# A change to a kernel

A Trainium2 kernel in raw Bass. Each change is traced through the code before it is run; then its result is given, and at the end why.

## The inputs

From the reference program:

~~~python
kernel_name = 'mk_lm_tower_d1_tok_ids256_r4_776507'
~~~

The reference program's inputs, by name, type and shape:

~~~text
x: int32 [8, 2048]
L0_tok_ple_table: float32 [32000, 512]
L0_attn_Wq_comp: float32 [64, 64]
L0_attn_Wkv_comp: float32 [64, 64]
L0_attn_Wqc: float32 [64, 48]
L0_attn_Wqr: float32 [64, 16]
L0_attn_Wkc: float32 [64, 48]
L0_attn_Wkr: float32 [64, 16]
L0_attn_Wv: float32 [64, 64]
L0_ffn_route_id: int32 [64]
L0_ffn_Wi: float32 [128, 64]
L0_ffn_bi: float32 [128]
L0_ffn_Wr: float32 [2, 16, 128, 128]
L0_ffn_br: float32 [2, 16, 128]
L0_ffn_Ws: float32 [2, 1, 128, 128]
L0_ffn_bs: float32 [2, 1, 128]
L0_ffn_Wo: float32 [64, 128]
L0_ffn_bo: float32 [64]
~~~

## The kernel

This version passes the check below.

~~~python
from contextlib import ExitStack
import concourse.bass as bass
import numpy as np
from concourse import mybir
from concourse.alu_op_type import AluOpType as ALU
ACT = mybir.ActivationFunctionType
AX = mybir.AxisListType
F32 = mybir.dt.float32
F32R = mybir.dt.float32r
BF16 = mybir.dt.bfloat16
I32 = mybir.dt.int32
P = 128
D = 64
BATCH, SEQ = 8, 2048
VOCAB, HIDDEN = 32000, 512
SLICE = 3
ROPE = 16
HID, N_LAYERS, N_EXPERTS = 128, 2, 16
ROUTED = BATCH * SEQ // 64
EPS = 1e-5
TILES = SEQ // P
QB = 512
BLOCKS = SEQ // QB
TPB = QB // P
EW = N_LAYERS * HID + N_LAYERS
WOW = 96
NEG = -1e30
def attention_chunks():
    chunks = []
    for i in range(BLOCKS):
        for kt in range(0, TPB * i, 2):
            chunks.append((i, [(kt, 0, QB, 0, ""), (kt + 1, 0, QB, QB, "")]))
        k = TPB * i
        chunks.append((i, [(k, 0, 512, 0, "edge"), (k + 1, 128, 384, 512, "edge")]))
        chunks.append((i, [(k + 2, 256, 256, 0, "edge"), (k + 3, 256, 256, 256, "full+edge")]))
    return chunks
CHUNKS = attention_chunks()
NS = len(CHUNKS)
LAST = [max(n for n, ch in enumerate(CHUNKS) if ch[0] == i) for i in range(BLOCKS)]
PBUF = 3
LAG = 2
def max_pieces():
    return [(t, g) for t in range(TILES) for g in range(t // TPB + 1)]
PIECES = max_pieces()
NM = len(PIECES)
T_EVENTS = sorted(
    [(3 * c + 4, 0, "xT", c) for c in range(BLOCKS)]
    + [(3 * c + 5, 0, "proj", c) for c in range(BLOCKS)]
    + [(3 * c + 7, 1, "kT", c) for c in range(BLOCKS)]
    + [(3 * c + 8, 1, "qT", c) for c in range(BLOCKS)]
    + [(s, 1, "mT", c) for c, s in enumerate((12, 16, NS + 2, NS + 10))]
)
NT = len(T_EVENTS)
T_ORDER = [(k, c) for _, _, _, k, c in sorted((s % NS, pt, s >= NS, k, c) for s, pt, k, c in T_EVENTS)]
T_TAIL = [(k, c) for s, _, k, c in T_EVENTS if s >= NS]
MAX_AT = {10: 2, 11: 2, 12: 1, 13: 2, 14: 2, 15: 3}
MAX_AT.update({s: 2 for s in range(16, NS + 10)})
F_EVENTS = sorted(
    [(h // 2, h % 2, "attn", i) for i, h in enumerate((8, 16, 38, 4))]
    + [((h + 2 * j) // 2, h % 2, k, c) for c, h in enumerate((18, 21, 28, 31))
       for j, k in enumerate(("x2T", "in", "mlp0", "mlp1", "out"))])
NF = len(F_EVENTS)
NF0 = 3
F_ORD = {(k, c): n for n, (_, _, k, c) in enumerate(F_EVENTS)}
F_ORD0 = {("attn", i): i for i in range(3)}
def tower_kernel(nc, ids, table, consts, rope, small, wi, wo, wr, ws, brt, bst, bi, bo, route, out):
    table_rows = table.rearrange("v (s d) -> (v s) d", d=D)
    out_v = out.rearrange("b (t p) d -> b p t d", p=P)
    with ExitStack() as ctx:
        def sb(name, shape, dt=F32):
            return ctx.enter_context(nc.sbuf_tensor(name, shape, dt))
        def bank(name, n=1):
            return ctx.enter_context(nc.psum_tensor(name, [P, 512 * n], F32))
        def sem(name):
            return ctx.enter_context(nc.semaphore(name))
        ident = sb("ident", [P, P])[:, :]
        conb = sb("conb", [P, 4 * P], BF16)
        identb, full_edge, edge, edge_q = conb[:, 0:P], conb[:, P:3 * P], conb[:, 2 * P:3 * P], conb[:, 3 * P:4 * P]
        rope_sb = sb("rope_sb", [P, 2, TILES, 2, ROPE])
        wqk = sb("wqk", [P, P])
        wv = sb("wv", [P, P])
        wi_sb = sb("wi_sb", [P, HID])
        wi_h = sb("wi_h", [P, HID], F32R)
        wi_l = sb("wi_l", [P, HID], F32R)
        wo_sb = sb("wo_sb", [P, WOW])
        experts = sb("experts", [P, N_EXPERTS + 1, EW])
        bi_sb = sb("bi_sb", [P, 1])
        bo_sb = sb("bo_sb", [P, D])
        route_i = sb("route_i", [1, 64], I32)
        route_f = sb("route_f", [1, 3, 64])
        route_e = sb("route_e", [1, 64], I32)
        rows_all = sb("rows_all", [P, P + TILES], I32)
        rows_now = sb("rows_now", [P, TILES], I32)
        gate = sb("gate", [P, 1])
        lnc = sb("lnc", [P, 3])
        G = [sb(f"G{n}", [P, TILES, D]) for n in range(2)]
        xn = [sb(f"xn{n}", [P, TILES, D]) for n in range(2)]
        stat = [sb(f"stat{n}", [P, 6, TILES]) for n in range(2)]
        Xs = [sb(f"Xs{n}", [P, TILES, P], F32R) for n in range(2)]
        XT = sb("XT", [P, QB])
        QK = sb("QK", [P, TPB, P])
        rt = sb("rt", [P, 2, TPB, 2, ROPE])
        QKs = sb("QKs", [P, TPB, 4 * D], F32R)
        QT = sb("QT", [P, QB], F32R)
        K1 = [sb(f"K1{n}", [P, SEQ], F32R) for n in range(2)]
        K2 = [sb(f"K2{n}", [P, SEQ], F32R) for n in range(2)]
        Q1 = [sb(f"Q1{n}", [P, SEQ], F32R) for n in range(2)]
        Q2 = [sb(f"Q2{n}", [P, SEQ], F32R) for n in range(2)]
        pm = [sb(f"pm{n}", [P, TPB, BLOCKS]) for n in range(2)]
        nm = [sb(f"nm{n}", [P, TPB]) for n in range(2)]
        mrow = sb("mrow", [TPB, P], F32R)
        prob_h = [sb(f"prob_h{n}", [P, 1024], F32R) for n in range(PBUF)]
        prob_l = [sb(f"prob_l{n}", [P, 1024], F32R) for n in range(PBUF)]
        prob = [sb(f"prob{n}", [P, 1024]) for n in range(2)]
        con = prob[0][:, 0:3 * P]
        sm = prob[1][0:D, 0:448]
        smc = prob[1][0:D, QB:QB + P]
        ids_i = prob[0][:, 3 * P:4 * P].bitcast(I32)
        ids_f = prob[0][:, 4 * P:6 * P].rearrange("p (n t) -> p n t", n=2)
        YS = sb("YS", [P, QB])
        rec = sb("rec", [P, TPB])
        att = sb("att", [P, TPB, D])
        H1 = [sb(f"H1{n}", [P, TILES, D]) for n in range(2)]
        H1b = sb("H1b", [P, TILES, D])
        X2s = sb("X2s", [P, TILES, P], F32R)
        X2T = sb("X2T", [P, QB], F32R)
        hid = [sb(f"hid{n}", [P, QB]) for n in range(3)]
        wexp = [sb(f"wexp{n}", [P, 2, EW]) for n in range(2)]
        O = [sb(f"O{n}", [P, TPB, D]) for n in range(2)]
        S = [bank(f"S{n}", 2) for n in range(2)]
        Y = bank("Y")
        M = bank("M")
        T = bank("T")
        F = bank("F")
        ids_in = sem("ids_in")
        load = sem("load")
        load2 = sem("load2")
        ready = sem("ready")
        folded = sem("folded")
        rows_ready = sem("rows_ready")
        gathered = sem("gathered")
        hres_in = sem("hres_in")
        ln_sum = [sem(f"ln_sum{n}") for n in range(2)]
        ln_xc = [sem(f"ln_xc{n}") for n in range(2)]
        ln_var = [sem(f"ln_var{n}") for n in range(2)]
        ln_sq = [sem(f"ln_sq{n}") for n in range(2)]
        ln_x = [sem(f"ln_x{n}") for n in range(2)]
        ln_h = [sem(f"ln_h{n}") for n in range(2)]
        ln_l = [sem(f"ln_l{n}") for n in range(2)]
        ones_in = sem("ones_in")
        turned = sem("turned")
        roped = sem("roped")
        split = sem("split")
        dup = [sem(f"dup{n}") for n in range(2)]
        mrow_in = sem("mrow_in")
        nm_ready = sem("nm_ready")
        s_full = sem("s_full")
        ph_ready, p_ready = sem("ph_ready"), sem("p_ready")
        pl_dve, pl_pool = sem("pl_dve"), sem("pl_pool")
        p_used = sem("p_used")
        y_free = sem("y_free")
        m_full, m_free = sem("m_full"), sem("m_free")
        t_full, t_free = sem("t_full"), sem("t_free")
        f_full, f_free = sem("f_full"), sem("f_free")
        h1_done = sem("h1_done")
        h1b_ready = sem("h1b_ready")
        w_in = [sem(f"w_in{n}") for n in range(2)]
        out_dma = [sem(f"out_dma{n}") for n in range(2)]
        def due(n):
            return not isinstance(n, int) or n > 0
        def t_at(k, c, b):
            tail = (k, c) in T_TAIL
            if isinstance(b, int) and b == 0 and not tail:
                return [o for o in T_ORDER if o not in T_TAIL].index((k, c))
            n = T_ORDER.index((k, c))
            if isinstance(b, int) and b == BATCH - 1 and tail:
                n = T_TAIL.index((k, c))
            return NT * (b + tail) - len(T_TAIL) + n
        def f_at(k, c, it):
            if isinstance(it, int) and it == 0:
                return F_ORD0[k, c]
            n = F_ORD[k, c]
            if isinstance(it, int) and it == BATCH and k != "attn":
                n -= sum(1 for i in range(3) if F_ORD["attn", i] < n)
            return NF * it + (NF0 - NF) + n
        def piece_at(step, tail):
            s = step + NS * tail
            if s not in MAX_AT:
                return []
            first = sum(n for x, n in MAX_AT.items() if x < s)
            return list(range(first, first + MAX_AT[s]))
        def lagging(b, par, s, lag):
            return (b, par, s - lag) if s >= lag else (b - 1, 1 - par, s - lag + NS)
        def exists(b):
            return not isinstance(b, int) or 0 <= b < BATCH
        def cut(s):
            _, parts = CHUNKS[s]
            width = parts[-1][3] + parts[-1][2]
            return width, width * 11 // 16
        def iteration(step_of, b, par):
            for s in range(NS):
                step_of(b, par, s)
        def run(eng, prologue, step_of):
            prologue()
            for b in (-2, -1, 0):
                iteration(step_of, b, b % 2)
            with eng.Fori(0, 3) as j:
                iteration(step_of, j * 2 + 1, 1)
                iteration(step_of, j * 2 + 2, 0)
            for b in (7, 8):
                iteration(step_of, b, b % 2)
        def on(b):
            if not isinstance(b, int):
                return True, True, True, True
            return 0 <= b < BATCH, 0 < b <= BATCH, -1 <= b < BATCH - 1, b < BATCH - 2
        block = ctx.enter_context(nc.Block())
        @block.sync
        def _(sp):
            def prologue():
                sp.dma_start(ids_i, ids).then_inc(ids_in, 16)
                sp.dma_start(ident, consts[:, 0:P]).then_inc(load, 16)
                sp.dma_start(con, consts[:, P:4 * P]).then_inc(load, 16)
                sp.dma_start(sm, small).then_inc(load, 16)
                sp.dma_start(rope_sb[:, :, :, :, :], rope).then_inc(load, 16)
                sp.dma_start(wi_sb[:, :], wi).then_inc(load, 16)
                sp.dma_start(route_i[:, :], route).then_inc(load2, 16)
                sp.dma_start(bi_sb[:, :], bi).then_inc(load2, 16)
                sp.dma_start(bo_sb[:, :], bo).then_inc(load2, 16)
                sp.dma_start(experts[:, N_EXPERTS, 0:2 * HID], ws).then_inc(load2, 16)
                sp.dma_start(experts[:, N_EXPERTS, 2 * HID:EW], bst).then_inc(load2, 16)
                sp.dma_start(experts[:, 0:N_EXPERTS, 0:2 * HID], wr).then_inc(load2, 16)
                sp.dma_start(experts[:, 0:N_EXPERTS, 2 * HID:EW], brt).then_inc(load2, 16)
                sp.wait_ge(ready, 1)
                sp.dma_start(wo_sb[:, 0:D], wo).then_inc(load2, 16)
            def step(b, par, s):
                attends, before, prepares, _ = on(b)
                if s == 0 and isinstance(b, int) and b == 0:
                    sp.wait_ge(ready, 4)
                if s == 13 and prepares:
                    if isinstance(b, int):
                        sp.wait_ge(gathered, 256 * (b + 2))
                    if due(b):
                        sp.wait_ge(h1b_ready, b)
                    sp.dma_start(H1[1 - par][:, :, :], G[1 - par][:, :, :]).then_inc(hres_in, 16)
                for (ev, _, k, c) in T_EVENTS:
                    if ev == s and prepares:
                        nb = b + 1
                        cols = slice(QB * c, QB * c + QB)
                        if k == "kT":
                            sp.wait_ge(t_free, t_at("kT", c, nb) + 1)
                            sp.dma_start(K2[1 - par][0:D, cols].bitcast(F32),
                                         K1[1 - par][0:D, cols].bitcast(F32)).then_inc(dup[c % 2], 16)
                        if k == "qT":
                            sp.wait_ge(t_free, t_at("qT", c, nb) + 1)
                            for dst, src in ((Q1[1 - par][0:D, cols], QT[D:P, :]), (Q1[1 - par][D:P, cols], QT[D:P, :]),
                                             (Q2[1 - par][0:D, cols], QT[0:D, :])):
                                sp.dma_start(dst.bitcast(F32), src.bitcast(F32)).then_inc(dup[c % 2], 16)
                    tail = ev - NS == s and attends
                    if (ev == s and prepares or tail) and k == "mT":
                        nb, q = (b, par) if tail else (b + 1, 1 - par)
                        sp.wait_ge(t_free, t_at("mT", c, nb) + 1)
                        sp.dma_start(Q2[q][D:D + 1, QB * c:QB * c + QB].bitcast(F32),
                                     mrow[:, :].bitcast(F32)).then_inc(mrow_in, 16)
                for (ev, _, k, c) in F_EVENTS:
                    if k == "x2T" and s == ev - 2 and before:
                        if c >= 2:
                            sp.wait_ge(f_free, f_at("mlp1", c - 2, b) + 1)
                        for r in range(2):
                            e = sp.value_load(route_e[0:1, bass.ds(8 * (b - 1) + 2 * c + r, 1)],
                                              min_val=0, max_val=N_EXPERTS)
                            sp.dma_start(wexp[c % 2][:, r, :], experts[:, bass.ds(e, 1), :].rearrange(
                                "p a n -> p (a n)")).then_inc(w_in[c % 2], 16)
                    if k == "out" and s == ev and before:
                        sp.wait_ge(f_free, f_at("out", c, b) + 1)
                        sp.dma_start(out_v[bass.ds(b - 1, 1), :, TPB * c:TPB * c + TPB, :].rearrange(
                            "a p t d -> (a p) t d"), O[c % 2][:, :, :]).then_inc(out_dma[c % 2], 16)
            run(sp, prologue, step)
            for n in range(2):
                sp.wait_ge(out_dma[n], 16 * (2 * BATCH + 1))
        @block.gpsimd
        def _(pool):
            def prologue():
                nc.gpsimd.memset(gate[:, :], 0.0)
                for n, x in enumerate((1.0 / D, EPS, -0.5)):
                    nc.gpsimd.memset(lnc[:, n:n + 1], x)
                nc.gpsimd.drain()
            def centre(n, src):
                p, st = nc.gpsimd, stat[n]
                p.tensor_tensor(st[:, 1, :], st[:, 0, :], lnc[:, 0:1].broadcast_to([P, TILES]), ALU.mult)
                p.drain()
                p.tensor_tensor(xn[n][:, :, :], src, st[:, 1, :].unsqueeze(2).broadcast_to([P, TILES, D]),
                                ALU.subtract).then_inc(ln_xc[n], 1)
            def normalise(n):
                p, st = nc.gpsimd, stat[n]
                for row, op in ((2, ALU.mult), (3, ALU.add), (4, ALU.pow)):
                    p.tensor_tensor(st[:, row + 1, :], st[:, row, :],
                                    lnc[:, row - 2:row - 1].broadcast_to([P, TILES]), op)
                    p.drain()
                p.tensor_tensor(xn[n][:, :, :], xn[n][:, :, :],
                                st[:, 5, :].unsqueeze(2).broadcast_to([P, TILES, D]), ALU.mult).then_inc(ln_x[n], 1)
            def low_part(n, xs):
                nc.gpsimd.tensor_tensor(xs[:, :, D:P], xn[n][:, :, :], xs[:, :, 0:D].bitcast(F32),
                                        ALU.subtract).then_inc(ln_l[n], 1)
            def step(b, par, s):
                attends, before, prepares, looks = on(b)
                lb, _, ls = lagging(b, par, s, 1)
                if exists(lb):
                    width, w = cut(ls)
                    pool.wait_ge(p_ready, NS * lb + ls + 1)
                    nc.gpsimd.tensor_tensor(prob_l[ls % PBUF][:, w:width], prob[ls % 2][:, w:width],
                                            prob_h[ls % PBUF][:, w:width].bitcast(F32),
                                            ALU.subtract).then_inc(pl_pool, 1)
                if s == 2 and prepares:
                    pool.wait_ge(ln_h[0], b + 2)
                    low_part(0, Xs[1 - par])
                if s == 7 and before:
                    pool.wait_ge(ln_h[1], b)
                    low_part(1, X2s)
                if s == 17 and looks:
                    pool.wait_ge(ln_sum[0], b + 3)
                    centre(0, G[par][:, :, :])
                if s == 19 and looks:
                    pool.wait_ge(ln_var[0], b + 3)
                    normalise(0)
                for (ev, _, k, c) in T_EVENTS:
                    if k == "proj" and ev == s and prepares:
                        nb = b + 1
                        pool.wait_ge(t_free, t_at("proj", c, nb) + 1)
                        r = QK[:, :, :].rearrange("p t (a d) -> p t a d", a=2)[:, :, :, D - ROPE:D]
                        cos, sin = (rope_sb[:, n, TPB * c:TPB * c + TPB] for n in range(2))
                        for half in range(2):
                            nc.gpsimd.tensor_tensor(rt[:, 1, :, :, half::2], r[:, :, :, 1 - half::2],
                                                    sin[:, :, :, half::2], ALU.mult)
                        nc.gpsimd.tensor_tensor(rt[:, 0], r, cos, ALU.mult).then_inc(turned, 1)
                        pool.wait_ge(turned, 4 * nb + c + 1)
                        nc.gpsimd.tensor_tensor(r, rt[:, 0], rt[:, 1], ALU.add).then_inc(roped, 1)
                if s == 2 and before:
                    pool.wait_ge(ln_sum[1], b)
                    centre(1, H1[1 - par][:, :, :])
                if s == 5 and before:
                    pool.wait_ge(ln_var[1], b)
                    normalise(1)
                if s == 1 and looks:
                    pool.wait_ge(rows_ready, b + 3)
                    if due(16 * (b + 1)):
                        pool.wait_ge(hres_in, 16 * (b + 1))
                    nc.gpsimd.tensor_tensor(gate[:, :], gate[:, :], gate[:, :], ALU.mult)
                if 1 <= s <= TILES and looks:
                    nc.gpsimd.indirect_dma_start(
                        out=G[par][:, s - 1, :], out_offset=None, in_=table_rows,
                        in_offset=bass.IndirectOffsetOnAxis(ap=rows_now[:, s - 1:s], axis=0),
                    ).then_inc(gathered, 16)
                if s == 12 and before:
                    pool.wait_ge(h1_done, 4 * b)
                    if not isinstance(b, int) or b > 1:
                        pool.wait_ge(f_free, f_at("out", 3, b - 1) + 1)
                    nc.gpsimd.tensor_tensor(H1b[:, :, :], H1[1 - par][:, :, :],
                                            bo_sb[:, :].unsqueeze(1).broadcast_to([P, TILES, D]),
                                            ALU.add).then_inc(h1b_ready, 1)
            run(pool, prologue, step)
        @block.scalar
        def _(act):
            def prologue():
                pass
            def relu(dst, src, bias):
                return nc.scalar.activation(dst, src, ACT.Relu, bias=bias)
            def step(b, par, s):
                attends, before, prepares, looks = on(b)
                if attends:
                    n = NS * b + s
                    i, parts = CHUNKS[s]
                    width = parts[-1][3] + parts[-1][2]
                    act.wait_ge(s_full, n + 1)
                    same = [m for m in range(NS) if m % PBUF == s % PBUF]
                    used = NS * b + s - PBUF + 1 if s >= PBUF else NS * (b - 1) + same[-1] + 1
                    if due(used):
                        act.wait_ge(p_used, used)
                    nc.scalar.activation(prob_h[s % PBUF][:, 0:width], S[s % 2][:, 0:width],
                                         ACT.Exp).then_inc(ph_ready, 1)
                for point in range(2):
                    if point == 1 and attends:
                        if due(n - 1):
                            act.wait_ge(pl_dve, n - 1)
                            act.wait_ge(pl_pool, n - 1)
                        nc.scalar.activation(prob[s % 2][:, 0:width], S[s % 2][:, 0:width],
                                             ACT.Exp).then_inc(p_ready, 1)
                    lb, _, ls = lagging(b, par, s, LAG)
                    if point == 1 and exists(lb) and ls in LAST:
                        act.wait_ge(p_used, NS * lb + ls + 1)
                        nc.scalar.activation(YS[:, :], Y[:, :], ACT.Copy).then_inc(y_free, 1)
                    for (ev, pt, k, c) in T_EVENTS:
                        tail = ev - NS == s and attends
                        if pt != point or not (ev == s and prepares or tail):
                            continue
                        nb, q = (b, par) if tail else (b + 1, 1 - par)
                        act.wait_ge(t_full, t_at(k, c, nb) + 1)
                        cols = slice(QB * c, QB * c + QB)
                        if k == "xT":
                            ins = nc.scalar.activation(XT[:, :], T[:, :], ACT.Copy)
                        if k == "proj":
                            ins = nc.scalar.activation(QK[:, :, :].rearrange("p t n -> p (t n)"), T[:, :], ACT.Copy)
                        if k == "kT":
                            ins = nc.scalar.activation(K1[q][:, cols], T[:, :], ACT.Copy)
                        if k == "qT":
                            if due(64 * (2 * nb + (c + 1) // 2)):
                                act.wait_ge(dup[(c + 1) % 2], 64 * (2 * nb + (c + 1) // 2))
                            ins = nc.scalar.activation(QT[:, :], T[:, :], ACT.Copy)
                        if k == "mT":
                            if due(16 * (4 * nb + c)):
                                act.wait_ge(mrow_in, 16 * (4 * nb + c))
                            ins = nc.scalar.activation(mrow[:, :], T[0:TPB, 0:P], ACT.Copy, scale=-1.0)
                        ins.then_inc(t_free, 1)
                    for (ev, pt, k, c) in F_EVENTS:
                        if pt != point or ev != s or not before or k in ("attn", "out"):
                            continue
                        act.wait_ge(f_full, f_at(k, c, b) + 1)
                        if k == "x2T":
                            ins = nc.scalar.activation(X2T[:, :], F[:, :], ACT.Copy)
                        if k == "in":
                            ins = relu(hid[0][:, :], F[:, :], bi_sb[:, 0:1])
                        if k in ("mlp0", "mlp1"):
                            layer = int(k[3])
                            for r in range(2):
                                ins = relu(hid[layer + 1][:, ROUTED * r:ROUTED * r + ROUTED],
                                           F[:, ROUTED * r:ROUTED * r + ROUTED],
                                           wexp[c % 2][:, r, 2 * HID + layer:2 * HID + layer + 1])
                        ins.then_inc(f_free, 1)
                if s == 2 and prepares:
                    act.wait_ge(ln_x[0], b + 2)
                    if due(NS * b):
                        act.wait_ge(p_used, NS * b)
                    nc.scalar.activation(Xs[1 - par][:, :, 0:D], xn[0][:, :, :], ACT.Copy).then_inc(ln_h[0], 1)
                if s == 3 and before:
                    act.wait_ge(ln_xc[1], b)
                    nc.scalar.activation(xn[0][:, :, :], xn[1][:, :, :], ACT.Square).then_inc(ln_sq[1], 1)
                if s == 6 and before:
                    act.wait_ge(ln_x[1], b)
                    nc.scalar.activation(X2s[:, :, 0:D], xn[1][:, :, :], ACT.Copy).then_inc(ln_h[1], 1)
                if s == 18 and looks:
                    act.wait_ge(ln_xc[0], b + 3)
                    nc.scalar.activation(xn[1][:, :, :], xn[0][:, :, :], ACT.Square).then_inc(ln_sq[0], 1)
            run(act, prologue, step)
        @block.tensor
        def _(pe):
            def prologue():
                pe.wait_ge(load, 16 * 5)
                pe.wait_ge(ready, 2)
                nc.tensor.matmul(T[:, P:P + D], sm[:, 0:P], sm[:, 256:320], start=True, stop=True)
                nc.tensor.matmul(T[:, P + D:2 * P], sm[:, P:2 * P], sm[:, 320:384], start=True, stop=True)
                nc.tensor.matmul(T[:, 2 * P:2 * P + D], smc[:, :], sm[:, 384:448], start=True,
                                 stop=True).then_inc(folded, 1)
                pe.wait_ge(ready, 3)
            def scores(b, par, s):
                n = NS * b + s
                i, parts = CHUNKS[s]
                if due(n - 1):
                    pe.wait_ge(p_ready, n - 1)
                if s == 0:
                    for d in dup:
                        pe.wait_ge(d, 128 * (b + 1))
                    pe.wait_ge(mrow_in, 16 * (4 * b + 2))
                if s == LAST[1] + 1:
                    pe.wait_ge(mrow_in, 16 * (4 * b + 3))
                if s == LAST[2] + 1:
                    pe.wait_ge(mrow_in, 16 * (4 * b + 4))
                for kt, q0, w, col, mask in parts:
                    dst = S[s % 2][:, col:col + w]
                    qs = slice(QB * i + q0, QB * i + q0 + w)
                    ks = slice(P * kt, P * kt + P)
                    nc.tensor.matmul(dst, K1[par][:, ks], Q1[par][:, qs], start=True, stop=False)
                    ins = nc.tensor.matmul(dst, K2[par][:, ks], Q2[par][:, qs], start=False, stop=not mask)
                    if mask == "edge":
                        ins = nc.tensor.matmul(dst[:, 0:P], identb, edge, start=False, stop=True)
                    if mask == "full+edge":
                        ins = nc.tensor.matmul(dst, identb, full_edge, start=False, stop=True)
                ins.then_inc(s_full, 1)
            def values(b, par, s):
                i, parts = CHUNKS[s]
                first = s == 0 or CHUNKS[s - 1][0] != i
                pe.wait_ge(ph_ready, NS * b + s + 1)
                if s == 0:
                    pe.wait_ge(ones_in, b + 1)
                if first:
                    if due(4 * b + i):
                        pe.wait_ge(y_free, 4 * b + i)
                for low in range(2):
                    if low:
                        pe.wait_ge(pl_dve, NS * b + s + 1)
                        pe.wait_ge(pl_pool, NS * b + s + 1)
                    for n, (kt, q0, w, col, _) in enumerate(parts):
                        last = s in LAST and n == len(parts) - 1 and low == 1
                        ins = nc.tensor.matmul(Y[:, q0:q0 + w], Xs[par][:, kt, :],
                                               (prob_l if low else prob_h)[s % PBUF][:, col:col + w],
                                               start=first and n == 0 and low == 0, stop=last)
                ins.then_inc(p_used, 1)
            def turn(k, c, nb, q):
                at = t_at(k, c, nb)
                if due(at):
                    pe.wait_ge(t_free, at)
                for j in range(TPB):
                    t = TPB * c + j
                    dst = T[:, P * j:P * j + P]
                    if k == "xT":
                        if j == 0 and c == 0:
                            pe.wait_ge(ln_l[0], nb + 1)
                        ins = nc.tensor.transpose(dst, Xs[q][:, t, :].bitcast(F32), ident)
                    if k == "proj":
                        if j == 0:
                            pe.wait_ge(t_free, t_at("xT", c, nb) + 1)
                        ins = nc.tensor.matmul(dst, XT[:, P * j:P * j + P], wqk[:, :], start=True, stop=True)
                    if k == "kT":
                        if j == 0:
                            pe.wait_ge(split, 4 * nb + c + 1)
                        ins = nc.tensor.transpose(dst, QKs[:, j, 2 * D:4 * D].bitcast(F32), ident)
                    if k == "qT":
                        ins = nc.tensor.transpose(dst, QKs[:, j, 0:2 * D].bitcast(F32), ident)
                if k == "mT":
                    pe.wait_ge(nm_ready, 4 * nb + c + 1)
                    ins = nc.tensor.transpose(T[0:TPB, 0:P], nm[c % 2][:, :], ident)
                ins.then_inc(t_full, 1)
            def piece(n, nb, q):
                t, g = PIECES[n]
                c = t // TPB
                if t % TPB == 0 and g == 0:
                    pe.wait_ge(dup[c % 2], 64 * (2 * nb + c // 2 + 1))
                if due(NM * nb + n):
                    pe.wait_ge(m_free, NM * nb + n)
                w = min(QB, P * (t + 1) - QB * g)
                last = g == c
                nc_w = max(w, 2 * P)
                ins = nc.tensor.matmul(M[:, 0:nc_w], Q1[q][:, P * t:P * t + P],
                                       K1[q][:, QB * g:QB * g + nc_w], start=True, stop=not last)
                if last:
                    ins = nc.tensor.matmul(M[:, w - P:w], identb, edge_q, start=False, stop=True)
                ins.then_inc(m_full, 1)
            def mlp(k, c, b):
                if due(f_at(k, c, b)):
                    pe.wait_ge(f_free, f_at(k, c, b))
                if k == "attn":
                    pe.wait_ge(y_free, 4 * b + c + 1 if c < 3 else 4 * b)
                    for j in range(TPB):
                        ins = nc.tensor.matmul(F[:, P * j:P * j + P], YS[:, P * j:P * j + P], wv[:, :],
                                               start=True, stop=True)
                if k == "x2T":
                    if c == 0:
                        pe.wait_ge(ln_l[1], b)
                    for j in range(TPB):
                        ins = nc.tensor.transpose(F[:, P * j:P * j + P], X2s[:, TPB * c + j, :].bitcast(F32), ident)
                if k == "in":
                    pe.wait_ge(f_free, f_at("x2T", c, b) + 1)
                    nc.tensor.matmul(F[:, :], wi_h[:, :], X2T[:, :], start=True, stop=False)
                    ins = nc.tensor.matmul(F[:, :], wi_l[:, :], X2T[:, :], start=False, stop=True)
                if k in ("mlp0", "mlp1"):
                    layer = int(k[3])
                    pe.wait_ge(f_free, f_at("in" if layer == 0 else "mlp0", c, b) + 1)
                    if layer == 0:
                        pe.wait_ge(w_in[c % 2], 32 * (2 * (b - 1) + c // 2 + 1))
                    for r in range(2):
                        cols = slice(ROUTED * r, ROUTED * r + ROUTED)
                        ins = nc.tensor.matmul(F[:, cols], wexp[c % 2][:, r, HID * layer:HID * layer + HID],
                                               hid[layer][:, cols], start=True, stop=True)
                if k == "out":
                    pe.wait_ge(f_free, f_at("mlp1", c, b) + 1)
                    for j in range(TPB):
                        ins = nc.tensor.matmul(F[:, P * j:P * j + WOW], hid[2][:, P * j:P * j + P],
                                               wo_sb[:, :], start=True, stop=True)
                ins.then_inc(f_full, 1)
            def step(b, par, s):
                attends, before, prepares, _ = on(b)
                if s == 0 and isinstance(b, int) and b == 0:
                    pe.wait_ge(ready, 4)
                if attends:
                    scores(b, par, s)
                todo = [(n, b + 1, 1 - par) for n in piece_at(s, 0)] if prepares else []
                todo += [(n, b, par) for n in piece_at(s, 1)] if attends else []
                half = (len(todo) + 1) // 2
                for point in range(2):
                    if point == 1:
                        lb, lpar, ls = lagging(b, par, s, LAG)
                        if exists(lb):
                            values(lb, lpar, ls)
                    now = todo[half:] if point else todo[:half]
                    if now:
                        piece(*now.pop(0))
                    for (ev, pt, k, c) in T_EVENTS:
                        if pt == point and ev == s and prepares:
                            turn(k, c, b + 1, 1 - par)
                        if pt == point and ev - NS == s and attends:
                            turn(k, c, b, par)
                    if now:
                        piece(*now.pop(0))
                    for (ev, pt, k, c) in F_EVENTS:
                        if pt == point and ev == s and (attends if k == "attn" and c < 3 else before):
                            mlp(k, c, b)
            run(pe, prologue, step)
        @block.vector
        def _(dve):
            def prologue():
                v = nc.vector
                dve.wait_ge(ids_in, 16)
                v.tensor_copy(ids_f[:, 0, :], ids_i[:, :])
                v.memset(rows_all[:, P:P + TILES].bitcast(F32), 0.0)
                v.drain()
                v.tensor_scalar(ids_f[:, 1, :], ids_f[:, 0, :], 0.0, float(VOCAB), ALU.is_lt, ALU.mult)
                v.drain()
                v.tensor_tensor(ids_f[:, 0, :], ids_f[:, 0, :], ids_f[:, 1, :], ALU.add)
                v.drain()
                v.tensor_scalar(ids_f[:, 0, :], ids_f[:, 0, :], 0.0, float(VOCAB - 1), ALU.max, ALU.min)
                v.drain()
                v.tensor_scalar(rows_all[:, 0:P], ids_f[:, 0, :], float(HIDDEN // D), float(SLICE), ALU.mult, ALU.add)
                v.drain()
                v.tensor_copy(rows_now[:, :], rows_all[:, 0:TILES]).then_inc(rows_ready, 1)
                v.memset(wo_sb[:, :], 0.0).then_inc(ready, 1)
                v.memset(wv[:, :], 0.0)
                dve.wait_ge(load, 16 * 5)
                v.tensor_scalar(smc[:, 0:D], sm[:, P:P + D], sm[:, P + D - 1:P + D], None, ALU.subtract)
                v.drain()
                v.tensor_copy(smc[:, D:P], smc[:, 0:D]).then_inc(ready, 1)
                v.tensor_copy(conb[:, 0:P], ident)
                v.tensor_copy(conb[:, P:4 * P], con)
                v.tensor_copy(wi_h[:, :], wi_sb[:, :])
                v.drain()
                v.tensor_tensor(wi_l[:, :], wi_sb[:, :], wi_h[:, :].bitcast(F32), ALU.subtract)
                dve.wait_ge(folded, 1)
                v.tensor_scalar(wqk[:, 0:D], T[:, P:P + D], D ** -0.5, None, ALU.mult)
                v.tensor_copy(wqk[:, D:P], T[:, P + D:2 * P])
                v.tensor_copy(wv[:, 0:D], T[:, 2 * P:2 * P + D])
                v.tensor_copy(wv[:, D:D + 1], ident[:, D - 1:D]).then_inc(ready, 1)
                for n in range(2):
                    v.memset(O[n][:, :, :], 0.0).then_inc(out_dma[n], 16)
                for q in (K2[0], Q2[0], K2[1], Q2[1]):
                    v.memset(q[D:P, :].bitcast(F32), 0.0)
                v.drain()
                for n in range(2):
                    v.memset(K2[n][D:D + 1, :].bitcast(F32), 1.0)
            def mlp_weights():
                v = nc.vector
                dve.wait_ge(load2, 16 * 8)
                for layer in range(N_LAYERS):
                    w = experts[:, N_EXPERTS, HID * layer:HID * layer + HID]
                    v.tensor_tensor(w, w, ident, ALU.add)
                v.drain()
                v.tensor_tensor(experts[:, 0:N_EXPERTS, :], experts[:, 0:N_EXPERTS, :],
                                experts[:, N_EXPERTS:N_EXPERTS + 1, :].broadcast_to([P, N_EXPERTS, EW]), ALU.add)
                v.tensor_copy(route_f[:, 0], route_i[:, :])
                v.drain()
                v.tensor_scalar(route_f[:, 1], route_f[:, 0], 0.0, None, ALU.is_ge)
                v.tensor_scalar(route_f[:, 2], route_f[:, 0], float(N_EXPERTS - 1), None, ALU.is_le)
                v.drain()
                v.tensor_tensor(route_f[:, 1], route_f[:, 1], route_f[:, 2], ALU.mult)
                v.tensor_scalar(route_f[:, 0], route_f[:, 0], -1.0, float(N_EXPERTS), ALU.max, ALU.min)
                v.drain()
                v.tensor_scalar(route_f[:, 0], route_f[:, 0], float(-N_EXPERTS), None, ALU.add)
                v.drain()
                v.tensor_tensor(route_f[:, 0], route_f[:, 0], route_f[:, 1], ALU.mult)
                v.drain()
                v.tensor_scalar(route_e[:, :], route_f[:, 0], float(N_EXPERTS), None, ALU.add).then_inc(ready, 1)
            def sums(n, which, src):
                nc.vector.tensor_reduce(stat[n][:, 2 * which, :], src, AX.X, ALU.add).then_inc(
                    (ln_sum if which == 0 else ln_var)[n], 1)
            def reduce_piece(n, nb):
                t, g = PIECES[n]
                c = t // TPB
                w = min(QB, P * (t + 1) - QB * g)
                dve.wait_ge(m_full, NM * nb + n + 1)
                nc.vector.tensor_reduce(pm[c % 2][:, t % TPB, g:g + 1], M[:, 0:w], AX.X, ALU.max).then_inc(m_free, 1)
                if t % TPB == TPB - 1 and g == c:
                    nc.vector.drain()
                    nc.vector.tensor_reduce(nm[c % 2][:, :], pm[c % 2][:, :, 0:c + 1], AX.X, ALU.max).then_inc(nm_ready, 1)
                    nc.vector.drain()
            def step(b, par, s):
                v = nc.vector
                attends, before, prepares, looks = on(b)
                if s == 1 and isinstance(b, int) and b == -1:
                    mlp_weights()
                if s == 0 and looks and not (isinstance(b, int) and b == -2):
                    if due(256 * (b + 2)):
                        dve.wait_ge(gathered, 256 * (b + 2))
                    v.tensor_copy(rows_now[:, :], rows_all[:, bass.ds(TILES * (b + 2), TILES)]).then_inc(rows_ready, 1)
                if s == 17 and looks:
                    dve.wait_ge(gathered, 256 * (b + 3))
                    sums(0, 0, G[par][:, :, :])
                if s == 19 and looks:
                    dve.wait_ge(ln_sq[0], b + 3)
                    sums(0, 1, xn[1][:, :, :])
                todo = [(n, b + 1) for n in piece_at(s, 0)] if prepares else []
                todo += [(n, b) for n in piece_at(s, 1)] if attends else []
                half = (len(todo) + 1) // 2
                for point in range(2):
                    for one in (todo[half:] if point else todo[:half]):
                        reduce_piece(*one)
                    lb, _, ls = lagging(b, par, s, 1)
                    if point == 0 and exists(lb):
                        _, w = cut(ls)
                        dve.wait_ge(p_ready, NS * lb + ls + 1)
                        v.tensor_tensor(prob_l[ls % PBUF][:, 0:w], prob[ls % 2][:, 0:w],
                                        prob_h[ls % PBUF][:, 0:w].bitcast(F32),
                                        ALU.subtract).then_inc(pl_dve, 1)
                    for (ev, pt, k, c) in T_EVENTS:
                        if point == 0 or not prepares:
                            continue
                        if k == "proj" and ev + 1 == s:
                            dve.wait_ge(roped, 4 * (b + 1) + c + 1)
                            if c > 0:
                                dve.wait_ge(t_full, t_at("qT", c - 1, b + 1) + 1)
                            v.tensor_copy(QKs[:, :, D:3 * D], QK[:, :, :])
                            v.drain()
                            low = QKs[:, :, :].rearrange("p t (f d) -> p t f d", f=4)[:, :, 0:4:3, :]
                            high = QKs[:, :, D:3 * D].rearrange("p t (a d) -> p t a d", a=2)
                            v.tensor_tensor(low, QK[:, :, :].rearrange("p t (a d) -> p t a d", a=2),
                                            high.bitcast(F32), ALU.subtract).then_inc(split, 1)
                        if k == "qT" and c == 3 and ev == s:
                            dve.wait_ge(t_full, t_at("xT", 3, b + 1) + 1)
                            v.memset(Xs[1 - par][:, :, D - 1:D].bitcast(F32), 1.0)
                            v.memset(Xs[1 - par][:, :, P - 1:P].bitcast(F32), 0.0).then_inc(ones_in, 1)
                    for (ev, pt, k, c) in F_EVENTS:
                        if pt != point or ev != s:
                            continue
                        if k == "attn" and (attends if c < 3 else before):
                            hb, q = (b, par) if c < 3 else (b - 1, 1 - par)
                            tiles = slice(TPB * c, TPB * c + TPB)
                            dve.wait_ge(f_full, f_at(k, c, b) + 1)
                            dve.wait_ge(hres_in, 16 * (hb + 1))
                            f = F[:, :].rearrange("p (t n) -> p t n", n=P)
                            v.reciprocal(rec[:, :].unsqueeze(2), f[:, :, D:D + 1])
                            v.drain()
                            v.tensor_tensor(att[:, :, :], f[:, :, 0:D], rec[:, :].unsqueeze(2).broadcast_to([P, TPB, D]),
                                            ALU.mult).then_inc(f_free, 1)
                            v.drain()
                            v.tensor_tensor(H1[q][:, tiles, :], att[:, :, :], H1[q][:, tiles, :],
                                            ALU.add).then_inc(h1_done, 1)
                        if k == "out" and before:
                            dve.wait_ge(f_full, f_at(k, c, b) + 1)
                            dve.wait_ge(h1b_ready, b)
                            dve.wait_ge(out_dma[c % 2], 16 * (2 * (b - 1) + c // 2 + 1))
                            f = F[:, :].rearrange("p (t n) -> p t n", n=P)
                            v.tensor_tensor(O[c % 2][:, :, :], f[:, :, 0:D], H1b[:, TPB * c:TPB * c + TPB, :],
                                            ALU.add).then_inc(f_free, 1)
                if s == 2 and before:
                    v.drain()
                    sums(1, 0, H1[1 - par][:, :, :])
                if s == 4 and before:
                    dve.wait_ge(ln_sq[1], b)
                    sums(1, 1, xn[0][:, :, :])
            run(dve, prologue, step)
_DTYPES = {"float32": F32, "int32": I32}
def shape_constants():
    k, q = np.arange(P)[:, None], np.arange(P)[None, :]
    edge = np.where(k > q, np.float32(NEG), np.float32(0))
    full = np.full((P, P), NEG, np.float32)
    consts = np.concatenate([np.eye(P, dtype=np.float32), full, edge, edge.T], axis=1)
    half = ROPE // 2
    theta = np.float32(1.0) / np.float32(10000.0) ** (np.arange(half, dtype=np.float32) / np.float32(half))
    angle = (np.arange(SEQ, dtype=np.float32)[:, None] * theta[None, :]).astype(np.float32)
    sin, cos = np.sin(angle), np.cos(angle)
    cos2 = np.repeat(cos, 2, axis=1)
    sin2 = np.stack([-sin, sin], axis=-1).reshape(SEQ, ROPE)
    tabs = np.stack([cos2, sin2]).reshape(2, TILES, P, 1, ROPE)
    tabs = np.broadcast_to(tabs, (2, TILES, P, 2, ROPE)).transpose(2, 0, 1, 3, 4)
    return np.ascontiguousarray(consts, np.float32), np.ascontiguousarray(tabs, np.float32)
def kernel(**inputs):
    import concourse.bacc as _bacc
    from concourse.bass_utils import run_bass_kernel_spmd as _run
    a = {k: np.asarray(v) for k, v in inputs.items()}
    at, ff = "L0_attn_", "L0_ffn_"
    consts, rope = shape_constants()
    wq, wkv = a[at + "Wq_comp"].T, a[at + "Wkv_comp"].T
    small = np.concatenate([wq, wq, wkv, wkv, a[at + "Wqc"], a[at + "Wqr"], a[at + "Wkc"], a[at + "Wkr"],
                            a[at + "Wv"]], axis=1)
    wit = a[ff + "Wi"].T
    arrays = {
        "ids": a["x"].reshape(P, P).T,
        "table": a["L0_tok_ple_table"],
        "consts": consts,
        "rope": rope,
        "small": small,
        "wi": np.concatenate([wit, wit], axis=0),
        "wo": a[ff + "Wo"].T,
        "wr": a[ff + "Wr"].transpose(3, 1, 0, 2).reshape(P, N_EXPERTS, N_LAYERS * HID),
        "ws": a[ff + "Ws"][:, 0].transpose(2, 0, 1).reshape(P, N_LAYERS * HID),
        "brt": a[ff + "br"].transpose(2, 1, 0),
        "bst": a[ff + "bs"][:, 0].T,
        "bi": a[ff + "bi"].reshape(P, 1),
        "bo": np.broadcast_to(a[ff + "bo"], (P, D)),
        "route": a[ff + "route_id"].reshape(1, 64),
    }
    nc = _bacc.Bacc("TRN2", target_bir_lowering=False, num_devices=1)
    feeds, args = {}, []
    for name, v in arrays.items():
        v = np.ascontiguousarray(v)
        feeds[f"in_{name}"] = v
        args.append(nc.dram_tensor(f"in_{name}", v.shape, _DTYPES[v.dtype.name], kind="ExternalInput").ap())
    args.append(nc.dram_tensor("out_0", (BATCH, SEQ, D), F32, kind="ExternalOutput").ap())
    tower_kernel(nc, *args)
    r = _run(nc, [feeds], core_ids=[0])
    return r.results[0]["out_0"]
~~~

## The check

Each version is built for the chip and then run in the instruction-level simulator with its race detector on. The run must end, and the outputs must be finite and agree with the reference within bounds. A version can fail by a data race, a semaphore race, a deadlock, NaN or inf, wrong values, a read of memory that it has not written, or a refusal by the build. The simulator fills memory that was never written with NaN and refuses most reads of bytes that still belong to an earlier tile.

## Change 1, to the kernel above

~~~diff
--- before.py
+++ after.py
@@ -53,7 +53,7 @@
 NT = len(T_EVENTS)
 T_ORDER = [(k, c) for _, _, _, k, c in sorted((s % NS, pt, s >= NS, k, c) for s, pt, k, c in T_EVENTS)]
 T_TAIL = [(k, c) for s, _, k, c in T_EVENTS if s >= NS]
-MAX_AT = {10: 2, 11: 2, 12: 1, 13: 2, 14: 2, 15: 3}
+MAX_AT = {10: 2, 11: 2, 13: 2, 14: 3, 15: 3}
 MAX_AT.update({s: 2 for s in range(16, NS + 10)})
 F_EVENTS = sorted(
     [(h // 2, h % 2, "attn", i) for i, h in enumerate((8, 16, 38, 4))]
@@ -196,7 +196,7 @@
         def cut(s):
             _, parts = CHUNKS[s]
             width = parts[-1][3] + parts[-1][2]
-            return width, width * 11 // 16
+            return width, width * 5 // 8
         def iteration(step_of, b, par):
             for s in range(NS):
                 step_of(b, par, s)
@@ -298,9 +298,6 @@
                     p.drain()
                 p.tensor_tensor(xn[n][:, :, :], xn[n][:, :, :],
                                 st[:, 5, :].unsqueeze(2).broadcast_to([P, TILES, D]), ALU.mult).then_inc(ln_x[n], 1)
-            def low_part(n, xs):
-                nc.gpsimd.tensor_tensor(xs[:, :, D:P], xn[n][:, :, :], xs[:, :, 0:D].bitcast(F32),
-                                        ALU.subtract).then_inc(ln_l[n], 1)
             def step(b, par, s):
                 attends, before, prepares, looks = on(b)
                 lb, _, ls = lagging(b, par, s, 1)
@@ -310,12 +307,6 @@
                     nc.gpsimd.tensor_tensor(prob_l[ls % PBUF][:, w:width], prob[ls % 2][:, w:width],
                                             prob_h[ls % PBUF][:, w:width].bitcast(F32),
                                             ALU.subtract).then_inc(pl_pool, 1)
-                if s == 2 and prepares:
-                    pool.wait_ge(ln_h[0], b + 2)
-                    low_part(0, Xs[1 - par])
-                if s == 7 and before:
-                    pool.wait_ge(ln_h[1], b)
-                    low_part(1, X2s)
                 if s == 17 and looks:
                     pool.wait_ge(ln_sum[0], b + 3)
                     centre(0, G[par][:, :, :])
@@ -433,7 +424,7 @@
                 if s == 3 and before:
                     act.wait_ge(ln_xc[1], b)
                     nc.scalar.activation(xn[0][:, :, :], xn[1][:, :, :], ACT.Square).then_inc(ln_sq[1], 1)
-                if s == 6 and before:
+                if s == 7 and before:
                     act.wait_ge(ln_x[1], b)
                     nc.scalar.activation(X2s[:, :, 0:D], xn[1][:, :, :], ACT.Copy).then_inc(ln_h[1], 1)
                 if s == 18 and looks:
@@ -658,6 +649,9 @@
             def sums(n, which, src):
                 nc.vector.tensor_reduce(stat[n][:, 2 * which, :], src, AX.X, ALU.add).then_inc(
                     (ln_sum if which == 0 else ln_var)[n], 1)
+            def low_part(n, xs):
+                nc.vector.tensor_tensor(xs[:, :, D:P], xn[n][:, :, :], xs[:, :, 0:D].bitcast(F32),
+                                        ALU.subtract).then_inc(ln_l[n], 1)
             def reduce_piece(n, nb):
                 t, g = PIECES[n]
                 c = t // TPB
@@ -677,6 +671,12 @@
                     if due(256 * (b + 2)):
                         dve.wait_ge(gathered, 256 * (b + 2))
                     v.tensor_copy(rows_now[:, :], rows_all[:, bass.ds(TILES * (b + 2), TILES)]).then_inc(rows_ready, 1)
+                if s == 3 and prepares:
+                    dve.wait_ge(ln_h[0], b + 2)
+                    low_part(0, Xs[1 - par])
+                if s == 8 and before:
+                    dve.wait_ge(ln_h[1], b)
+                    low_part(1, X2s)
                 if s == 17 and looks:
                     dve.wait_ge(gathered, 256 * (b + 3))
                     sums(0, 0, G[par][:, :, :])
~~~

### Trace

1. The diff, hunk by hunk.
   - `MAX_AT`: steps 10 to 15 change from 2,2,1,2,2,3 to 2,2,none,2,3,3. It touches bank M, `pm`, `nm`, `m_full`, `m_free`, `nm_ready`.
   - `cut`: the split column goes from 11/16 to 5/8 of the width. It touches `prob_l`, `prob`, `prob_h`.
   - gpsimd: `low_part` is removed, with the s==2 wait on `ln_h[0]` and the s==7 wait on `ln_h[1]`.
   - scalar: the `X2s` high copy moves from s==6 to s==7, with its wait on `ln_x[1]`.
   - vector: `low_part` is defined there and called at s==3 (`Xs`, `xn[0]`, `ln_l[0]`) and s==8 (`X2s`, `xn[1]`, `ln_l[1]`), before the step's other work.

2. `MAX_AT` counts. NS = 2+4+6+8 = 20 and NM = 4·(1+2+3+4) = 40. The new sum is 2+2+2+3+3 = 12, plus 14 steps of 2 for s = 16..29, giving 40. Block 0's pieces 0..3 fall at steps 10 and 11, and mT 0 is at step 12. Block 1's pieces 4..11 fall at 13 (4,5), 14 (6,7,8), 15 (9,10,11), and mT 1 is at step 16. `nm_ready` is therefore incremented at steps 11 and 15, ahead of both. `piece_at(12, 0)` returns `[]`, and `first` sums over the smaller keys, so no index is skipped.

3. Do tensor and vector queues still agree at step 14? `half` = 2 on both. The tensor queue issues piece 6, the turn of point 0 (proj 3), piece 7, then piece 8 at point 1. The vector queue reduces 6, 7, then 8. Each matmul waits `m_free` at NM·nb+n, so M alternates as before. Piece 4 waits for `dup[1]`, fed by kT 1 at step 10 and qT 1 at step 11, which now lie further back. This closes.

4. `cut`: widths 1024, 896, 512 give 640, 560, 320. The vector queue writes `0:w` and gpsimd `w:width` from one function, so the halves meet exactly. `values` waits both `pl_dve` and `pl_pool`. Closed.

5. Operands of the moved instruction: three SBUF tensors starting at partition 0, F32R output as before, all legal on VectorE. `ln_l[0]` and `ln_l[1]` now have one incrementer each, the vector queue, with counts still b+2 and b.

6. Can the new waits hang? Vector step 3 waits `ln_h[0]` from the end of scalar step 2. That scalar step needs `p_used` NS·b (last values in tensor step 1), `ln_x[0]` from gpsimd step 19 of the previous iteration, and `pl_dve` from vector step 1. Its tail mT needs `nm_ready` from pieces ending at tail step 1. None needs vector step 3. Vector step 8 waits `ln_h[1]` from the end of scalar step 7, which needs `ln_x[1]` (gpsimd step 5), `pl_dve` (vector step 6) and kT 0, whose `split` comes at vector step 6. The readers are `turn("xT", 0)` at step 4 and x2T 0 at step 9, both later. No cycle appears.

7. `X2s` reuse. Scalar writes columns 0:D at step 7 after having waited `f_full` for x2T 3 at step 15 of the previous iteration. The vector write of D:P follows `ln_h[1]`. The previous transposes are thereby finished before either half is rewritten.

8. `xn[1]` read by the vector `low_part(1)` at step 8. The next writer is scalar's Square at s==18, behind `ln_xc[0]`; gpsimd raises that after `ln_sum[0]`, which the vector queue raises at s==17. VectorE is a strict FIFO and the reduction's completion carries the earlier read through the chain; additionally scalar waits `f_full` for x2T, which waited `ln_l[1]`. Ordered.

9. `Xs[1-par]` low columns: the previous readers are `values` of iteration b-1. Scalar waits `p_used` NS·b before raising `ln_h[0]`, and the vector write follows that. The later ones/zeros memset shares the vector queue and waits `t_full` of xT 3, which depends on `ln_l[0]`. Ordered.

10. `xn[0]` read by the vector `low_part(0)` at step 3. Who writes `xn[0]` next? Scalar at s==3: `act.wait_ge(ln_xc[1], b)`, then `nc.scalar.activation(xn[0][:, :, :], xn[1][:, :, :], ACT.Square)`. In the old code gpsimd ran `low_part(0, ...)` at s==2 ahead of `centre(1, ...)` at s==2, so `ln_xc[1]` came behind the read of `xn[0]`. With the read removed from gpsimd, that implication is gone.

11. Does a chain through the vector queue replace it? `centre(1)` waits `ln_sum[1]` ≥ b, raised by `sums(1, 0, ...)` at the end of vector step 2. `low_part(0)` is issued at the start of vector step 3, after that increment. So `ln_xc[1]` proves nothing about it.

12. Other scalar waits before the Square, with b = 1 (n = 23 at s = 3):
    - `s_full` ≥ 24: scores(3) waits `p_ready` ≥ 22 and follows tensor step 2, whose pieces need `m_free` from vector step 2 at latest.
    - `p_used` ≥ 21 for `prob_h`.
    - `pl_dve` ≥ 22 and `pl_pool` ≥ 22: chunks through step 1, subtracted in vector and gpsimd step 2.
    - `ls` = 1 is in LAST, so `p_used` ≥ 22: values(1) waits `pl_dve` ≥ 22, again vector step 2.
    - T events at s = 3: none, xT 0 being at 4. F events: none.

13. Could values(1) sit behind something from vector step 3? Tail pieces at step 3 are 26 and 27. Piece 26 at point 0 waits for piece 25's release, vector step 2 point 1. Piece 27 waits for 26, reduced in vector step 3, but it is issued after values(1) at point 1. So `p_used` ≥ 22 can arrive without it. `ln_l[0]` is awaited only by tensor step 4.

14. Scope: `prepares` and `before` both hold for b = 1..6. At b = 0 there is no Square at s==3, so the first exposure is b = 1. Both instructions cover all 1024 fp32 columns of `xn[0]` on 128 partitions. The slow gpsimd `centre(1)` may usually delay the Square past the read, so values might survive, but no semaphore orders the pair.

15. Weighing. Counts, splits, new waits and the `X2s`/`xn[1]` moves hold. The fault is the unordered vector read and scalar write of `xn[0]` at step 3 of iteration 1, present on every schedule as a missing order. Wrong values would need an actual overlap and rank below. The forecast is a data race report.

Verdict before the run: it fails with a data race (chance of passing: 7 in 100).

### Result

The version failed with a data race.

~~~text
RaceCondition: Single-core race (core 0)
WRITE(xn0) without proper synchronization with prior op READ(xn0) which is DVE instruction #178, but this WRITE is only synchronized with DVE instructions through #177.
Prior Instruction I-6187 : DVE TensorTensor wait:S[ln_h0]>=R[DVE_tmp_6112] out=[dt.float32r@Xs0_set+64:[[2048, 128], [128, 16], [1, 64]]] in=[dt.float32@xn0_set:[[1024, 128], [1, 1024]], dt.float32@Xs0_set:[[2048, 128], [128, 16], [1, 64]]] op=AluOpType.subtract  update:S[ln_l0]++1
Current Instruction I-2059 : ACT Activation wait:S[ln_xc1]>=R[Activation_tmp_1988] out=[dt.float32@xn0_set:[[1024, 128], [1, 1024]]] in=[dt.float32@xn1_set:[[1024, 128], [1, 1024]], 0, 1, 0] func=ActivationFunctionType.Square  update:S[ln_sq1]++1
~~~

## Trying a fix

Steps 10 and 11 found this: DVE #178, I-6187, is `low_part(0)` reading `xn0`; I-2059 is the scalar Square. Its wait on `ln_xc1` reaches only through #177, likely `sums(1, 0)`. The Square must await the read's own completion, `ln_l[0]`, whenever `prepares` holds.

~~~diff
--- before.py
+++ after.py
@@ -424,4 +424,6 @@
                 if s == 3 and before:
                     act.wait_ge(ln_xc[1], b)
+                    if prepares:
+                        act.wait_ge(ln_l[0], b + 2)
                     nc.scalar.activation(xn[0][:, :, :], xn[1][:, :, :], ACT.Square).then_inc(ln_sq[1], 1)
                 if s == 7 and before:
~~~

`low_part(0)` of iteration b raises `ln_l[0]` to b + 2, so the Square now follows its read. At b = 7 and 8 no such read is issued and the count stays at 8; the `prepares` guard avoids a hang. Vector step 3 needs `ln_h[0]` from scalar step 2, already issued, so no cycle appears. Later `ln_l[0]` increments follow the counted ones on one queue. A hidden second race remains the chief risk. Chance of passing: 90 in 100.

The patched version passed the check.

The run confirms that the added wait removes the race and brings neither a deadlock nor a second fault; the patched version was not run on a chip. The patch cures the fault. It holds the scalar queue before the Square until the vector read of `xn[0]` is over, and keeps the whole change. At b = 7 the Square needs no such wait: `ln_xc[1]` reaches it from vector step 2, later than the read of b = 6.

## Why change 1 failed

The rule that decides is that a count covers only what precedes its increment; it comes from the code and the message. Before the change the read stood on the gpsimd queue ahead of `centre(1, ...)`, which drains before raising its count, so that count implied the read was over.

The Trainium skill's architecture overview says the engines run in parallel and unsynchronised access to one memory is a real hazard, so a chip could form a wrong low part in `Xs` (not run).

The trace in hindsight. The forecast was right. Steps 10 and 11 decided it: the read left the queue that raised `ln_xc[1]`, and it "is issued at the start of vector step 3, after that increment". Steps 12 and 13 hold: they close the other routes at b = 1, s = 3.

The result settles that no other wait orders the pair. Step 14's remark that gpsimd "may usually delay the Square" is a guess that the result leaves open. The run that stopped on the race tested neither the whole of the cycle check in step 6 nor the `xn[1]` order in step 8. The patched version bears out both: it ran to the end, with one wait more than step 6 considered, and it adds no wait on `ln_l[1]`, so the `xn[1]` order stood without one. Step 8 names the next writer of `xn[1]` for b = 1 to 6 alone: at b = 7, where `looks` is false, it is `centre(1, ...)` of the next iteration, behind the `ln_sum[1]` that the vector queue raises after the read.

To carry over. When a read moves to another engine's queue, list every later writer of the buffer that was ordered only by the old queue's own drains or waits or through a count that the old queue raised at the read or after it, and check whether that writer's wait chain reaches an increment that the new queue raises on the read itself, on a later compute instruction, or at or behind a drain that follows the read.
